# A change to a kernel

A Trainium2 kernel in raw Bass. Each change is traced through the code before it is run; then its result is given, and at the end why.

## The inputs

From the reference program:

~~~python
kernel_name = 'mk_prb_d2_jaxref_r8_62faa0'
~~~

The reference program's inputs, by name, type and shape:

~~~text
L0_attn_encoding: float32 [4, 1024, 128]
L0_attn_R: float32 [128, 128]
L0_ffn_gate_w: float32 [16, 128]
L0_ffn_w_gate: float32 [16, 128, 64]
L0_ffn_w_up: float32 [16, 128, 64]
L0_ffn_w_down: float32 [16, 64, 128]
L0_ffn_ws_gate: float32 [128, 64]
L0_ffn_ws_up: float32 [128, 64]
L0_ffn_ws_down: float32 [64, 128]
L1_attn_w_q: float32 [128, 128]
L1_attn_s_q: float32 []
L1_attn_b_q: float32 [128]
L1_attn_w_k: float32 [128, 128]
L1_attn_s_k: float32 []
L1_attn_b_k: float32 [128]
L1_attn_w_v: float32 [128, 128]
L1_attn_s_v: float32 []
L1_attn_b_v: float32 [128]
L1_attn_w_o: float32 [128, 128]
L1_attn_s_o: float32 []
L1_attn_b_o: float32 [128]
L1_ffn_g1: float32 [128]
L1_ffn_g2: float32 [128]
L1_ffn_w_down: float32 [128, 64]
L1_ffn_wq: float32 [64, 64]
L1_ffn_wk: float32 [64, 64]
L1_ffn_wv: float32 [64, 64]
L1_ffn_w_up: float32 [64, 128]
L1_ffn_router_w: float32 [128, 8]
L1_ffn_w1: float32 [8, 128, 256]
L1_ffn_w2: float32 [8, 256, 128]
L1_ffn_w3: float32 [8, 128, 256]
~~~

## The kernel

This version passes the check below. Parts that the changes do not touch are left out, as marked.

~~~python
from contextlib import ExitStack
import numpy as np
import concourse.bass as bass
from concourse import mybir
F32 = mybir.dt.float32
BF16 = mybir.dt.bfloat16
ALU = mybir.AluOpType
ACT = mybir.ActivationFunctionType
AX_X = mybir.AxisListType.X
P = 128
B, S, D = 4, 1024, 128
T = S // P
HALF = 512
HEADS = 16
PARTS = 3
HD = 8
HF = HD + 1
HDC = 4
HFC = HDC + 1
ROWS = PARTS * PARTS * HF
ROWSC = PARTS * PARTS * HFC
GH = 4
GROUPS = HEADS // GH
GR = GH * PARTS * HF
GRC = GH * PARTS * HFC
CW = P // GH
OC = GH * HF
# ... lines 28 to 30 left out
L = 64
# ... lines 32 to 72 left out
class Steps:
    def __init__(self, eng, sem, base):
        self.eng, self.sem, self.base, self.n = eng, sem, base, 0
    def done(self, ins):
        ins.then_inc(self.sem, 1)
        self.n += 1
    def wait(self):
        self.eng.wait_ge(self.sem, self.base + self.n)
def build(nc, h):
    with ExitStack() as ctx:
# ... lines 83 to 99 left out
        cos = const_f[:, P + OC:P + OC + 2 * T].rearrange("p (t f) -> p t f", f=2)
        sin = const_f[:, P + OC + 2 * T:P + OC + 4 * T].rearrange("p (t f) -> p t f", f=2)
# ... lines 102 to 125 left out
        res = sb("res", S)
        qkv = sb("qkv", 3 * S)
        buf = sb("buf", T * S)
        q_parts = sb("q_parts", T * HEADS * PARTS * HF, BF16)
        k_parts = sb("k_parts", T * HEADS * PARTS * HF, BF16)
# ... lines 131 to 133 left out
        o_sb = sb("o_sb", S)
# ... lines 135 to 138 left out
        rstd_c = sb("rstd_c", T)
# ... lines 140 to 143 left out
        rsum_g = sb("rsum_g", T * GH)
        nmax0 = sb("nmax0", T)
        sum0 = sb("sum0", T)
        rsum = sb("rsum", T)
        routes = sb("routes", T * PARTS * CW, BF16)
        slot = lambda n: buf[:, n * S:(n + 1) * S]
        p0 = [slot(0), slot(1)]
        pT0 = slot(2)
        encR = slot(3)
        sg = [slot(4)[:, 0:HALF], slot(4)[:, HALF:]]
        gu = [slot(5)[:, 0:HALF], slot(5)[:, HALF:]]
        hid = [slot(6)[:, 0:HALF], slot(6)[:, HALF:]]
        yT = slot(7)
        routeT = kT[:, 0:S]
# ... lines 158 to 165 stand in the diff
        heads_out, heads_outT = q_tok, k_tok
        heads_c = v_tok[:, 0:T * L]
        heads_cT = slot(5)[0:L, :]
        xn0 = qT[:, 2 * S:4 * S].bitcast(F32)
        x0 = kT[:, 2 * S:4 * S].bitcast(F32)
        k_rest = slot(7)
        mT = k_tok[:, 0:HALF].bitcast(BF16)
        v_c = k_tok[:, HALF:]
        q_parts_c, k_parts_c = x_b[:].bitcast(BF16), xnT[:].bitcast(BF16)
        PC = T * GROUPS * GRC
        qpc = q_parts_c[:, 0:PC].rearrange("p (n a d) -> p n a d", a=PARTS, d=HFC)
        kpc = k_parts_c[:, 0:PC].rearrange("p (n a d) -> p n a d", a=PARTS, d=HFC)
        q_turn_c, k_turn_c = q_parts[0:GR, 0:S], q_parts[0:GR, S:2 * S]
        qp = q_parts[:].rearrange("p (n a d) -> p n a d", a=PARTS, d=HF)
        kp = k_parts[:].rearrange("p (n a d) -> p n a d", a=PARTS, d=HF)
        heads4 = lambda ap: ap.rearrange("p (t n d) -> p t n d", t=T, d=HD)
        turned4 = turned.rearrange("p (t n d) -> p t n d", t=T, d=HDC)
        v_st = v_ones[:].rearrange("p (k j c) -> p k j c", j=GH, c=CW)
        mp = m_parts[:].rearrange("p (t j a) -> p t j a", a=PARTS, j=GH)
        rt = routes[:].rearrange("p (t a e) -> p t a e", a=PARTS, e=CW)
# ... lines 186 to 192 stand in the diff
        ps = [ctx.enter_context(nc.psum_tensor(f"ps{n}", [P, S], F32)) for n in range(4)]
        names = """first_in weights_in x_in out_stored setup_done var0_ready std0_ready var_ready std_ready
# ... lines 195 to 201 stand in the diff
        s = {n: sem(n) for n in names}
        block = ctx.enter_context(nc.Block())
# ... lines 204 to 210 stand in the diff
        FRONT = LOGITS + 1
        ROUTES = 5
        AHEAD = 10
        FRONT_PS = 3
        Y_BANK, SPREAD_BANK, LOGIT_BANK = 4, 5, 2
        def front_stages(step):
            count = FRONT + ROUTES - AHEAD
            return [AHEAD + k for k in range(count) if k * 2 * C1 // count == step]
        QKV_BANKS = (0, 1, 2, 3, 6, 7)
        QKV_C_BANKS = (2, 3, 6, 7)
        PIECES = [[(j, t, half, lo, min(lo + HALF, (t + 1) * P if causal else S))
                   for j in range(GH) for t in range(T) for half, lo in enumerate(range(0, (t + 1) * P if causal else S, HALF))]
                  for causal in (False, True)]
        UNITS = [[(kc, j, max(kc * P, half * HALF) if causal else half * HALF, (half + 1) * HALF)
                  for kc in range(T) for j in range(GH) for half in range(2) if not (causal and kc * P >= (half + 1) * HALF)]
                 for causal in (False, True)]
        NP, NU = [len(p) for p in PIECES], [len(u) for u in UNITS]
        UNIT_BANKS = (0, 1, 2), (0, 1)
# ... lines 229 to 234 stand in the diff
        def banks_of_units(kind, last):
            return LAST_BANKS if kind == 1 and last else UNIT_BANKS[kind]
        def piece_bank(kind, g, i):
            if kind == 1 and g > 0:
                return bank((PIECE_BANKS + (MORE_BANK,))[i % 3]), 3
            if kind == 1 or i < EARLY:
# ... lines 241 to 245 left out
        def plan(kind, g):
            todo = [[] for _ in range(NU[kind] + 1)]
            def spread(items, lo, hi):
                for k, item in enumerate(items):
                    todo[lo + k * (hi - lo) // len(items)].append(item)
            first, last = (kind, g) == (0, 0), (kind, g) == (1, GROUPS - 1)
            after = kind if g < GROUPS - 1 else 1
            pieces = [] if last else [("piece", i) for i in range(NP[after])]
            end = [("values", 0), ("values", 1), ("outputs", 0), ("outputs", 1)] if not first else []
# ... lines 255 to 273 left out
        def _(sp):
# ... lines 275 to 284 left out
            for n, (dst, src) in enumerate(loads):
                sp.dma_start(dst, src).then_inc(s["first_in" if n < N_FIRST else "weights_in"], 16)
            def store(b):
                sp.wait_ge(s["out_ready"], CREDIT + b + 1)
                sp.dma_start(out_view[bass.ds(b, 1)].rearrange("b p t d -> (b p) t d"),
                             res[:].rearrange("p (t d) -> p t d", d=D)).then_inc(s["out_stored"], 16)
            def max_rows(b):
                for kind, features in enumerate((HF, HFC)):
                    a = 2 * b + kind
                    with sp.Fori(0, GROUPS) as g:
                        sp.wait_ge(s["mt_ready"], a * GROUPS + g + 1)
                        for j in range(GH):
                            rows = slice(features - 1, features + 2 * PARTS * features, PARTS * features)
                            sp.dma_start(qT[rows, bass.ds((g * GH + j) * S, S)], mT[j * PARTS:(j + 1) * PARTS, :]).then_inc(s["m_rows"], 16)
# ... lines 299 to 306 left out
            sp.wait_ge(s["out_stored"], 16 * B + 16)
        @block.gpsimd
        def _(pool):
            with pool.Fori(0, B) as b:
                for kind, (ready, values, hd) in enumerate(((1, v_tok, HD), (2, v_c, HDC))):
                    a = 2 * b + kind
                    with pool.Fori(0, GROUPS) as g:
                        pool.wait_ge(s["left_done"], (2 * b + ready) * 2 * (PARTS - 1))
                        pool.wait_ge(s["pv_done"], CREDIT + (a * GROUPS + g) * T)
                        pool.tensor_copy(v_st[:, :, :, 0:hd], values.rearrange("p (t n) -> p t n", t=T)
                                         [:, :, bass.ds(g * GH * hd, GH * hd)].rearrange("p t (j c) -> p t j c", c=hd)).then_inc(s["v_staged"], 1)
        @block.vector
        def _(dve):
            dve.memset(v_ones[:], 0.0).then_inc(s["max_done"], CREDIT)
            dve.memset(routes[:], 0.0).then_inc(s["pv_done"], CREDIT)
            dve.memset(kp[:, :, 1:, HD:HF], 0.0).then_inc(s["norm_done"], CREDIT)
            dve.memset(kp[:, :, 0, HD:HF], 1.0).then_inc(s["kc_ready"], CREDIT)
            dve.memset(nmax0[:], 0.0).then_inc(s["out_ready"], CREDIT)
            dve.memset(tops[:, 0:T], 0.0).then_inc(s["out_stored"], 16)
            dve.memset(tops[:, T:], 0.0).then_inc(s["stack_ready"], CREDIT)
            dve.wait_ge(s["max_done"], CREDIT)
            dve.wait_ge(s["pv_done"], CREDIT)
            dve.memset(rt[:, :, 0, E0:E0 + 1], 1.0).then_inc(s["setup_done"], 1)
            dve.memset(v_st[:, :, :, HD:HF], 1.0).then_inc(s["setup_done"], 1)
            dve.wait_ge(s["first_in"], 16 * N_FIRST)
            def tiles(ap):
                return ap.rearrange("p (t c) -> p t c", t=T)
            def half_statistics(st, src, half):
                for t in range(half * T // 2, (half + 1) * T // 2):
                    st.done(dve.bn_stats(stats[:, 6 * t:6 * t + 6], src[:, t * D:(t + 1) * D]))
            def statistics(st, src):
                half_statistics(st, src, 0)
                half_statistics(st, src, 1)
                join_statistics(st)
            def join_statistics(st):
                st.wait()
                even, odd = field[:, :, 1], field[:, :, 4]
                st.done(dve.tensor_tensor(means, even, odd, ALU.add))
                st.done(dve.tensor_tensor(apart, even, odd, ALU.subtract))
                st.done(dve.tensor_tensor(variances, field[:, :, 2], field[:, :, 5], ALU.add))
                st.wait()
                st.done(dve.tensor_scalar(means, means, 0.5, None, ALU.mult))
                st.done(dve.scalar_tensor_tensor(apart, apart, 0.25, apart, ALU.mult, ALU.mult))
                st.wait()
                st.done(dve.scalar_tensor_tensor(variances, variances, 1.0 / D, apart, ALU.mult, ALU.add))
                st.wait()
            field = stats[:].rearrange("p (t k) -> p t k", k=6)
            means, variances, apart = (mv[:, n * T:(n + 1) * T] for n in range(3))
            def inverse_deviation(st, root_done, count, dst=rstd):
                dve.wait_ge(s[root_done], count)
                st.done(dve.reciprocal(dst[:], var[:]))
                st.wait()
            def variance(st, done):
                join_statistics(st)
                dve.tensor_scalar(var[:], variances, EPS, None, ALU.add).then_inc(s[done], 1)
# ... lines 362 to 367 left out
            def top2(st, score, experts, rev, scale, eps, steps=range(ROUTES)):
                n = T * experts
                view = lambda k: small[:, k * T * E0:k * T * E0 + n].rearrange("p (t e) -> p t e", e=experts)
                eq, key, hot1, left = view(2), view(3), view(4), view(5)
# ... lines 372 to 374 left out
                def best(src, value):
                    st.done(dve.tensor_reduce(value, src, AX_X, ALU.max))
                    st.wait()
                    st.done(dve.tensor_tensor(eq, src, wide(value), ALU.is_equal))
                    st.wait()
                    st.done(dve.tensor_tensor(key, eq, order, ALU.mult))
                def first_of_equals(hot):
                    st.done(dve.tensor_reduce(col(4), key, AX_X, ALU.max))
                    st.wait()
                    st.done(dve.tensor_tensor(hot, key, wide(col(4)), ALU.is_equal))
                for step in steps:
                    st.wait()
                    if step == 0:
                        best(score, col(2))
                    elif step == 1:
                        first_of_equals(hot1)
                        st.wait()
# ... lines 392 to 394 left out
                    elif step == 3:
                        first_of_equals(eq)
                        st.wait()
                        st.done(dve.tensor_tensor(hot1, hot1, eq, ALU.add))
                        st.done(dve.scalar_tensor_tensor(col(5), col(2), eps, col(3), ALU.add, ALU.add))
                        st.wait()
                        st.done(dve.tensor_tensor(key, hot1, score, ALU.mult))
                        st.done(dve.reciprocal(col(6), col(5)))
                    else:
                        st.done(dve.scalar_tensor_tensor(left, key, scale, wide(col(6)), ALU.mult, ALU.mult))
                        st.wait()
                        for part in range(PARTS):
# ... lines 407 to 412 left out
                            st.wait()
                            st.done(dve.tensor_tensor(left, left, dst, ALU.subtract))
                            st.wait()
            def mixture(b, base, chunks, hid_rows, beside=None, first_half=None):
                route_steps = steps_of_routes(beside) if beside is not None else None
                for n in range(2 * chunks):
# ... lines 419 to 421 left out
                    dve.tensor_tensor(gu[n % 2][0:m, :], sg[n % 2][0:m, :], ps[n % 2][0:m, HALF:], ALU.mult).then_inc(s["gu_ready"], 1)
# ... lines 423 to 426 left out
                    dve.tensor_tensor(hid[n % 2][0:m, :], gu[n % 2][0:m, :], bank(SPREAD_BANK)[0:m, :], ALU.mult).then_inc(s["hid_ready"], 1)
# ... lines 428 to 434 left out
            def front(b, stage):
# ... lines 436 to 449 left out
                elif TILES <= stage < LOGITS and part == 2:
                    dve.wait_ge(s["p0_ready"], b * T + t + 1)
                    st.done(dve.reciprocal(rsum[:, t:t + 1], sum0[:, t:t + 1]))
                    st.wait()
                    dve.wait_ge(s["o0_psum"], b * T + t + 1)
                    dve.scalar_tensor_tensor(x0[:, t * D:(t + 1) * D], ps[FRONT_PS][:, 0:D], rsum[:, t:t + 1],
                                             x_b[:, t * D:(t + 1) * D], ALU.mult, ALU.add).then_inc(s["o0_used"], 1)
            LN_STEPS = 14
            def front_routes(b, step, st):
                e0, score = small[:, 0:T * E0], small[:, T * E0:2 * T * E0]
                if step == 0:
                    dve.wait_ge(s["e_ready"], 2 * b + 1)
                    st.done(dve.tensor_scalar(e0, e0, 1.0, None, ALU.add))
                    st.wait()
# ... lines 464 to 469 left out
            def batch(b, last):
                st = Steps(dve, s["dve_steps"], b * DVE_STEPS)
                def left_of(kind, part):
                    n = 2 * b + kind
                    for u, (src, left, parts) in enumerate(splits(kind)):
                        dve.wait_ge(s["part_done"], 2 * (PARTS * n + part) + u + 1)
                        if part:
                            dve.wait_ge(s["left_done"], 2 * ((PARTS - 1) * n + part - 1) + u + 1)
                        dve.tensor_tensor(left, left if part else src, parts(part), ALU.subtract).then_inc(s["left_done"], 1)
# ... lines 479 to 484 left out
                def maxima(kind, g):
                    G = (2 * b + kind) * GROUPS + g
                    ms = Steps(dve, s["m_steps"], G * M_STEPS)
                    dve.wait_ge(s["max_done"], CREDIT + pieces_before(b, kind, g) + NP[kind])
                    m, r = nm[:, 0], m_rest[:].rearrange("p (t j) -> p t j", j=GH)
                    two = T // 2 if kind == 1 else 0
                    ms.done(dve.tensor_tensor(m[:, two:], m[:, two:], nm[:, 1, two:], ALU.min))
                    ms.wait()
                    ms.done(dve.tensor_copy(mp[:, :, :, 0], m))
                    ms.wait()
                    ms.done(dve.tensor_tensor(r, m, mp[:, :, :, 0], ALU.subtract))
                    ms.wait()
                    ms.done(dve.tensor_copy(mp[:, :, :, 1], r))
                    ms.wait()
                    ms.done(dve.tensor_tensor(r, r, mp[:, :, :, 1], ALU.subtract))
                    ms.wait()
                    assert ms.n == M_STEPS
                    dve.tensor_copy(mp[:, :, :, 2], r).then_inc(s["m_split"], 1)
                    dve.wait_ge(s["mt_psum"], G + 1)
                    dve.tensor_copy(mT[0:MR, :], piece_bank(kind, g, NP[kind])[0][0:MR, :].bitcast(BF16)).then_inc(s["mt_ready"], 1)
                def stack_keys(g, m):
                    dve.wait_ge(s["kc_psum"], (b * GROUPS + g) * TURNS + m + 1)
                    if m == 0:
                        dst, src = k_turn_c, side_bank(g, "k", m)[0:GR, :].bitcast(BF16)
                    else:
# ... lines 510 to 521 stand in the diff
                            stack_keys(how[0], how[1])
                        elif what == "outputs" and how[0] == 1:
                            outputs(G - 1, *((g - 1, kind) if step > 0 else (GROUPS - 1, 0)))
# ... lines 525 to 532 stand in the diff
                        beside(0, g, 1)
                    beside(0, GROUPS - 1, GROUPS - 1)
                    for g in range(GROUPS):
                        beside(1, g, g)
                    if following is not None:
                        front(following, 0)
                        front(following, 1)
                    outputs((2 * b + 2) * GROUPS - 1, GROUPS - 1, 1)
                def outputs(G, g, kind):
                    hd, dst = ((HD, heads_out), (HDC, heads_c))[kind]
                    dve.wait_ge(s["ot_psum"], G + 1)
                    o = bank(SIDE_BANK)[:, 0:T * OC].rearrange("p (t j c) -> p t j c", j=GH, c=HF)
                    inv = rsum_g[:].rearrange("p (t j) -> p t j", j=GH)
                    dve.reciprocal(inv, o[:, :, :, HD]).then_inc(s["rsum_done"], 1)
                    dve.wait_ge(s["rsum_done"], G + 1)
                    dst = tiles(dst)[:, :, bass.ds(g * GH * hd, GH * hd)].rearrange("p t (j d) -> p t j d", d=hd)
                    dve.tensor_tensor(dst, o[:, :, :, 0:hd], inv.unsqueeze(3).to_broadcast([P, T, GH, hd]), ALU.mult).then_inc(s["norm_done"], 1)
                def residual0(half):
                    tok = slice(half * HALF, (half + 1) * HALF)
                    dve.wait_ge(s["ytok_psum"], 3 * b + half + 1)
                    dve.wait_ge(s["o0_used"], b * T + T)
                    st.done(dve.tensor_tensor(x1[:, tok], x0[:, tok], ps[FRONT_PS][:, tok], ALU.add))
                    st.wait()
                    half_statistics(st, x1, half)
                mixture(b, 0, C0, lambda c: P if c < C0 - 1 else M0, first_half=lambda: residual0(0))
                residual0(1)
                variance(st, "var_ready")
                inverse_deviation(st, "std_ready", 3 * b + 1)
                normalise(x1, xn, "tok_ready")
                st.done(dve.tensor_tensor(var[:], rstd[:], rstd[:], ALU.mult))
                st.wait()
                st.done(dve.tensor_tensor(var[:], var[:], variances, ALU.mult))
                st.wait()
                dve.tensor_scalar(var[:], var[:], EPS, None, ALU.add).then_inc(s["var_ready"], 1)
                st.done(dve.memset(qp[:, :, :, HD:HF], 0.0))
                for t in range(T):
                    dve.wait_ge(s["qkv_psum"], T * b + t + 1)
                    for n, dst in enumerate((q_tok, k_tok, v_tok)):
                        ins = dve.scalar_tensor_tensor(dst[:, t * D:(t + 1) * D], bank(QKV_BANKS[t % len(QKV_BANKS)])[:, n * D:(n + 1) * D], scale4[:, n:n + 1],
                                                       bias4[:, n * D:(n + 1) * D], ALU.mult, ALU.add)
                    ins.then_inc(s["qkv_used"], 1)
                dve.wait_ge(s["qkv_used"], T * b + T)
                left_of(0, 0)
# ... lines 576 to 610 stand in the diff
                st.wait()
                statistics(st, res)
                st.done(dve.tensor_tensor(var[:], means, means, ALU.mult))
                st.wait()
                dve.scalar_tensor_tensor(var[:], var[:], EPS, variances, ALU.add, ALU.add).then_inc(s["var_ready"], 1)
                if not last:
                    front(b + 1, 7)
                inverse_deviation(st, "std_ready", 3 * b + 3)
                for t in range(T):
                    ins = dve.scalar_tensor_tensor(q_tok[:, t * D:(t + 1) * D], res[:, t * D:(t + 1) * D], rstd[:, t:t + 1], g2[:],
                                                   ALU.mult, ALU.mult)
                    if t % (T // 2) == T // 2 - 1:
                        ins.then_inc(s["tok_ready"], 1)
                st.done(dve.scalar_tensor_tensor(x1[:], ps[2][:], scale4[:, 3:4], x1[:], ALU.mult, ALU.add))
                st.wait()
                st.done(dve.tensor_tensor(tiles(x1[:]), tiles(x1[:]), bias4[:, 3 * D:4 * D].unsqueeze(1).to_broadcast([P, T, D]), ALU.add))
                st.wait()
                st.done(dve.tensor_tensor(x1[:], x1[:], res[:], ALU.add))
                z = small[:, 0:T * E1].rearrange("p (t e) -> p t e", e=E1)
                prob = small[:, T * E0:T * E0 + T * E1].rearrange("p (t e) -> p t e", e=E1)
                wide1 = lambda c: c.unsqueeze(2).to_broadcast([P, T, E1])
# ... lines 632 to 634 left out
                st.wait()
                dve.tensor_tensor(z, logits, wide1(tops[:, 0:T]), ALU.subtract).then_inc(s["shift1_ready"], 1)
                dve.wait_ge(s["e_ready"], 2 * b + 2)
                st.done(dve.tensor_reduce(tops[:, T:2 * T], z, AX_X, ALU.add))
                st.wait()
                st.done(dve.reciprocal(tops[:, 0:T], tops[:, T:2 * T]))
                st.wait()
                st.done(dve.tensor_tensor(prob, z, wide1(tops[:, 0:T]), ALU.mult))
                st.wait()
# ... lines 644 to 647 left out
                dve.wait_ge(s["ytok_psum"], 3 * b + 3)
                dve.tensor_tensor(res[:], x1[:], ps[1][:], ALU.add).then_inc(s["out_ready"], 1)
# ... lines 650 to 656 left out
            dve.tensor_scalar(w_down[:], w_down[:], g1[:, 0:1], None, ALU.mult).then_inc(s["setup_done"], 1)
# ... lines 658 to 661 left out
        def _(act):
# ... lines 663 to 695 left out
            def mixture(b, which, base, chunks, hid_rows, beside=None):
                for n in range(2 * chunks):
                    m = hid_rows(n % chunks)
                    act.wait_ge(s["gu_psum"], STEPS * b + base + n + 1)
                    act.activation(sg[n % 2][0:m, :], ps[n % 2][0:m, 0:HALF], ACT.Silu).then_inc(s["sg_ready"], 1)
# ... lines 701 to 708 left out
            def leave(b, which, half):
                act.wait_ge(s["down_done"], STEPS * b + (half + 1) * (C0, C1)[which] + (0, 2 * C0)[which])
                act.activation(yT[:, half * HALF:(half + 1) * HALF], bank(Y_BANK), ACT.Copy).then_inc(s["y_ready"], 1)
            def routes_out(b, n):
                act.wait_ge(s["rt_psum"], 2 * b + n + 1)
                act.activation(routeT[0:PARTS * CW, :], bank(SPREAD_BANK)[0:PARTS * CW, :].bitcast(BF16), ACT.Copy).then_inc(s["rt_ready"], 1)
            def batch(b, last):
                def part_of(kind, part):
                    n = 2 * b + kind
                    if part == 0:
                        act.wait_ge(s[("qkv_used", "turned_ready")[kind]], (b + 1) * (T, 1)[kind])
                    for u, (src, left, parts) in enumerate(splits(kind)):
                        if part:
                            act.wait_ge(s["left_done"], 2 * ((PARTS - 1) * n + part - 1) + u + 1)
                        act.activation(parts(part), left if part else src, ACT.Copy).then_inc(s["part_done"], 1)
                def stacks(g):
                    for n in range(2 + 2 * GH):
                        act.wait_ge(s["stack_psum"], (b * GROUPS + g) * (2 + 2 * GH) + n + 1)
                        src = ps[n % 2 * 2]
                        if n < 2:
                            act.activation((q_turn, k_turn)[n], src[0:GR, 0:HALF].bitcast(BF16), ACT.Copy).then_inc(s["stack_ready"], 1)
                        else:
                            act.activation((qT, kT)[n % 2][:, bass.ds((g * GH + n // 2 - 1) * S, S)], src[:],
                                           ACT.Copy).then_inc(s["stack_ready"], 1)
                def stack_queries(g, m):
                    act.wait_ge(s["qc_psum"], (b * GROUPS + g) * TURNS + m + 1)
                    if m == 0:
                        dst, src = q_turn_c, side_bank(g, "q", m)[0:GR, :].bitcast(BF16)
                    else:
                        at = g * GH * S + (m - 1) * HALF
                        dst, src = qT[:, at:at + HALF], side_bank(g, "q", m)
                    act.activation(dst, src, ACT.Copy).then_inc(s["qc_ready"], 1)
                def outputs(G):
                    act.wait_ge(s["pv_done"], CREDIT + (G + 1) * T)
                    act.activation(o_sb[:], ps[2][:], ACT.Copy).then_inc(s["o_evac"], 1)
                def group(kind, g, step):
                    G = (2 * b + kind) * GROUPS + g
                    first = (b * GROUPS + g) * NU[kind]
                    todo = plan(kind, step)
                    banks = banks_of_units(kind, step == GROUPS - 1)
                    for i, (kc, j, lo, hi) in enumerate(UNITS[kind]):
                        for what, *how in todo[i]:
                            if what == "stack" and how[2] == "q":
# ... lines 752 to 757 stand in the diff
                        if j == 0:
                            act.wait_ge(s["pv_done"], CREDIT + G * T + kc - 1)
                        act.activation(slot(kc % 2 * GH + j)[:, lo:hi], bank(banks[i % len(banks)])[:, 0:hi - lo], ACT.Exp,
                                       scale=SCALES[kind]).then_inc(s[P_READY[kind]], 1)
                SCALES = float(1.0 / np.sqrt(np.float32(HD))), float(1.0 / np.sqrt(np.float32(HDC)))
                def attentions():
# ... lines 764 to 771 left out
                root(b, 0)
                root(b, 1)
                evacuate(b, 0, xnT)
                act.wait_ge(s["ct_psum"], b + 1)
                act.activation(cT[0:L, :], ps[2][0:L, :], ACT.Copy).then_inc(s["ct_ready"], 1)
                for part in range(PARTS):
# ... lines 778 to 784 stand in the diff
                if not last:
                    front(b + 1, 2)
                    front(b + 1, 3)
                evacuate(b, 2, heads_cT, L)
                if not last:
                    front(b + 1, 4)
# ... lines 791 to 806 left out
        def _(pe):
# ... lines 808 to 858 left out
            def mixture(b, which, base, chunks, hid_rows, wg, wu, wd, spread, xT, beside=None):
                def down(n):
                    half, c = n // chunks, n % chunks
                    m = hid_rows(c)
                    if c == 0 and half == 1:
                        pe.wait_ge(s["y_ready"], 4 * b + 2 * which + 1)
# ... lines 865 to 867 left out
                def back(first, end):
                    pe.wait_ge(s["y_ready"], 4 * b + 2 * which + end * 2 // T)
                    for t in range(first, end):
                        ins = pe.transpose(ps[(FRONT_PS, 1)[which]][:, t * P:(t + 1) * P], yT[:, t * P:(t + 1) * P], ident_f)
                    ins.then_inc(s["ytok_psum"], 1)
                for n in range(2 * chunks):
# ... lines 874 to 876 left out
                    if n == 1 and which == 0:
                        pe.wait_ge(s["out_ready"], CREDIT + b)
                    pe.matmul(ps[n % 2][0:m, 0:HALF], wg[:, c * P:c * P + m], xT[:, tok], start=True, stop=True)
                    pe.matmul(ps[n % 2][0:m, HALF:], wu[:, c * P:c * P + m], xT[:, tok], start=True, stop=True).then_inc(s["gu_psum"], 1)
# ... lines 881 to 887 left out
                    pe.matmul(bank(SPREAD_BANK)[0:m, :], spread(c, m), routeT[0:PARTS * CW, tok], start=True, stop=True).then_inc(s["spread_psum"], 1)
# ... lines 889 to 892 left out
            def batch(b, last):
# ... lines 894 to 898 left out
                def stacks(g, n):
                    pe.wait_ge(s["stack_ready"], (b * GROUPS + g) * (2 + 2 * GH) + n - 1 + CREDIT)
# ... lines 901 to 909 left out
                def stacks_c(g, m, side):
                    count = (b * GROUPS + g) * TURNS + m
                    late = 1 if g == 0 and m >= 2 else 0
                    if side == "q":
                        if m >= 1 or g >= 1:
                            pe.wait_ge(s["qc_ready"], count - late)
                        if g >= 1:
                            pe.wait_ge(s["kc_ready"], count + CREDIT)
                        parts, pick, turned_parts, done = q_parts_c, pick_qc, q_turn_c, "qc_psum"
                    else:
                        if g >= 1:
                            pe.wait_ge(s["qc_ready"], count + 1)
                        else:
                            pe.wait_ge(s["kc_ready"], count - late + CREDIT)
# ... lines 924 to 933 left out
                def piece(kind, g, i):
# ... lines 935 to 937 left out
                    if i >= gone and not (kind == 0 and i == EARLY):
                        pe.wait_ge(s["max_done"], CREDIT + pieces_before(b, kind, g) + i - gone + 1)
# ... lines 940 to 971 left out
                def outputs(G, half):
                    if half == 0:
                        pe.wait_ge(s["norm_done"], CREDIT + G)
# ... lines 975 to 979 left out
                def group(kind, g, step):
# ... lines 981 to 985 left out
                    for i in range(NU[kind] + 1):
                        if i == 1:
                            pe.wait_ge(s["m_rows"], 16 * GH * (G + 1))
                            if (kind, step) == (0, GROUPS - 1):
                                pe.wait_ge(s["qc_ready"], b * GROUPS * TURNS + TURNS)
                                pe.wait_ge(s["kc_ready"], b * GROUPS * TURNS + TURNS + CREDIT)
# ... lines 992 to 996 left out
                        for what, *how in todo[i]:
                            if what == "values":
                                values(*before, T - 1, how[0])
                            elif what == "outputs":
                                outputs(G - 1, how[0])
                            elif what == "stack":
                                if how[1:] == [0, "q"] and how[0] > 0:
                                    pe.wait_ge(s["norm_done"], CREDIT + G)
                                if how == [0, 1, "k"]:
                                    pe.wait_ge(s["mt_ready"], G + 1)
                                stacks_c(*how)
                            elif what == "piece":
                                if how[0] == 0:
                                    pe.wait_ge(s["mt_ready"], G + 1)
                                if how[0] == 0 and after == 1:
                                    pe.wait_ge(s["qc_ready"], (b * GROUPS + later + 1) * TURNS)
                                    pe.wait_ge(s["kc_ready"], (b * GROUPS + later + 1) * TURNS + CREDIT)
                                if how[0] == EARLY and after == 0 and step > 0:
                                    pe.wait_ge(s["norm_done"], CREDIT + G)
                                piece(after, later, how[0])
                            else:
                                maxima(after, later)
                def attentions():
                    pe.wait_ge(s["part_done"], 2 * PARTS * (2 * b + 1))
                    each = 2 + 2 * GH
# ... lines 1022 to 1028 stand in the diff
                            pe.wait_ge(s["stack_ready"], CREDIT + b * GROUPS * each + 2 * j + 4)
                        piece(0, 0, i)
                        while out - 8 < (GROUPS * each - 8) * (i + 1) // NP[0]:
                            stacks(out // each, out % each)
# ... lines 1033 to 1042 stand in the diff
                    values(1, GROUPS - 1, T - 1, 0)
                    values(1, GROUPS - 1, T - 1, 1)
                mixture(b, 0, 0, C0, lambda c: P if c < C0 - 1 else M0, wg0, wu0, wd0,
                        lambda c, m: sel0[0:PARTS * CW, c * P:c * P + m], xnT)
                def turned_tile(n, t):
                    if t % (T // 2) == 0:
                        pe.wait_ge(s["tokT_ready"], 8 * b + 2 * n + t * 2 // T + 1)
                turn(xn, ready="tok_ready", count=4 * b)
                for t in range(T):
                    if t < 2:
                        pe.wait_ge(s["tokT_ready"], 8 * b + t + 1)
                    if t >= len(QKV_BANKS):
                        pe.wait_ge(s["qkv_used"], T * b + t - len(QKV_BANKS) + 1)
                    pe.matmul(bank(QKV_BANKS[t % len(QKV_BANKS)])[:, 0:3 * D], xnT[:, t * P:(t + 1) * P], wqkv[:], start=True, stop=True).then_inc(s["qkv_psum"], 1)
                    if t == 1:
                        for half in range(2):
                            ins = pe.matmul(ps[2][0:L, half * HALF:(half + 1) * HALF], w_down[:], xnT[:, half * HALF:(half + 1) * HALF],
                                            start=True, stop=True)
                        ins.then_inc(s["ct_psum"], 1)
                pe.wait_ge(s["ct_ready"], b + 1)
                pe.wait_ge(s["qkv_used"], T * b + T)
                for t in range(T):
                    ins = pe.matmul(bank(QKV_C_BANKS[t // 2])[:, t % 2 * 3 * L:(t % 2 + 1) * 3 * L], cT[0:L, t * P:(t + 1) * P], wqkv1[0:L, :],
                                    start=True, stop=True)
                ins.then_inc(s["qkv_c_psum"], 1)
# ... lines 1068 to 1079 left out
                pe.wait_ge(s["norm_done"], CREDIT + (2 * b + 2) * GROUPS)
# ... lines 1081 to 1140 left out
~~~

## The check

Each version is built for the chip and then run in the instruction-level simulator with its race detector on. The run must end, and the outputs must be finite and agree with the reference within bounds. A version can fail by a data race, a semaphore race, a deadlock, NaN or inf, wrong values, a read of memory that it has not written, or a refusal by the build. The simulator fills memory that was never written with NaN and refuses most reads of bytes that still belong to an earlier tile. The race detector takes semaphore waits and drains, with what follows from them, as order. Queue order serves between TensorE's matmuls and transposes, except in the row-tile case below; on another engine it does not order a compute instruction's write after an earlier compute instruction's read, whatever the distance. It also counts as data races, when nothing orders them, two engines on one PSUM bank and 32-partition quadrant, reads included; two matmuls from different row tiles of one tiling mode into one bank and quadrant; and two Pool instructions in which different Q7 cores both read or both write the same 16 partitions, the cores being counted from each operand's start partition. A wait on an engine's compute instruction covers its earlier compute instructions. Most reads of SBUF or PSUM bytes last written under another tensor's name are refused, padding included.

## Change 1, to the kernel above

~~~diff
--- before.py
+++ after.py
@@ -158,8 +158,10 @@
         tT = qT[:, 0:2 * S].bitcast(F32)
         rest = slot(0)
         small = slot(1)[:, 0:6 * T * E0]
-        spin_a, spin_b = slot(1), slot(2)
-        cT, qk_c, turned = slot(3), slot(4), slot(5)
+        cT, qk_c = slot(3), res[:]
+        parts_room, parts_room_k = q_parts[:].bitcast(F32), k_parts[:].bitcast(F32)
+        turned, rest_c = parts_room[:, 0:S], parts_room[:, S:S + T * HEADS * HDC]
+        spin_a, spin_b, k_rest_c = (parts_room_k[:, n * HALF:(n + 1) * HALF] for n in range(3))
         q_turn = slot(6)[0:GR, 0:HALF].bitcast(BF16)
         k_turn = slot(6)[0:GR, HALF:].bitcast(BF16)
         q_tok, k_tok, v_tok = (qkv[:, n * S:(n + 1) * S] for n in range(3))
@@ -186,7 +188,8 @@
         def splits(kind):
             hd = (HD, HDC)[kind]
             sources = (heads4(q_tok), heads4(k_tok)) if kind == 0 else (turned4[:, :, 0:HEADS, :], turned4[:, :, HEADS:, :])
-            left = [ap[:, 0:HEADS * T * hd].rearrange("p (t n d) -> p t n d", t=T, d=hd) for ap in (rest, k_rest)]
+            left = [ap[:, 0:HEADS * T * hd].rearrange("p (t n d) -> p t n d", t=T, d=hd)
+                    for ap in ((rest, k_rest), (rest_c, k_rest_c))[kind]]
             parts = [lambda part, to=to: to[:, :, part, 0:hd].rearrange("p (t n) d -> p t n d", t=T)
                      for to in ((qp, kp), (qpc, kpc))[kind]]
             return list(zip(sources, left, parts))
@@ -195,7 +198,7 @@
         x_norm_ready xT_psum xT_ready tok_ready tokT_psum tokT_ready
         encr_psum encr_ready s0_psum max0_ready p0_ready pt_psum pt_ready o0_psum o0_used
         logit_psum shift1_ready e_ready route_ready rt_psum rt_ready gu_psum spread_psum sg_ready gu_ready hid_ready down_done
-        y_ready ytok_psum out_ready qkv_psum qkv_used ct_psum ct_ready qkv_c_psum turned_ready part_done left_done
+        y_ready ytok_psum out_ready qkv_psum qkv_used ct_psum ct_ready qkv_c_psum qkv_c_used turned_ready part_done left_done
         stack_psum stack_ready qc_psum qc_ready kc_psum kc_ready
         s_psum max_done m_steps m_split mt_psum mt_ready m_rows st_psum st_psum_causal p_ready p_ready_causal pv_done o_evac ot_psum
         norm_done v_staged proj_psum dve_steps front_steps rsum_done""".split()
@@ -204,7 +207,7 @@
         N_FIRST = 4
         N_WEIGHTS = 17
         CREDIT = 2
-        DVE_STEPS = 91
+        DVE_STEPS = 90
         FRONT_STEPS = 45
         M_STEPS = 5
         TURN_X, ENCODE, TILES, LOGITS = 2, 3, 4, 4 + 3 * T
@@ -229,6 +232,7 @@
         PIECE_BANKS, MORE_BANK = (6, 7), 2
         LAST_BANKS = (0, 1, 2) + PIECE_BANKS
         SIDE_BANK = 3
+        CAUSAL_FROM, CAUSAL_LEFT, CAUSAL_PARTS = 12, (44, 56), (34, 46, 60)
         PRELUDE, EARLY = 10, 12
         def bank(n):
             return ps[n // 2][:, n % 2 * HALF:(n % 2 + 1) * HALF]
@@ -510,12 +514,47 @@
                         at = g * GH * S + (m - 1) * HALF
                         dst, src = kT[:, at:at + HALF], side_bank(g, "k", m)
                     dve.tensor_scalar(dst, src, 1.0, None, ALU.mult).then_inc(s["kc_ready"], 1)
+                def rotate(step):
+                    pairs = qk_c.rearrange("p (t n f two) -> p t n f two", t=T, n=2 * HEADS, two=2)
+                    turned_pairs = turned.rearrange("p (t n f two) -> p t n f two", t=T, n=2 * HEADS, two=2)
+                    left4 = spin_a.rearrange("p (t n f) -> p t n f", t=T, f=2)
+                    right4 = spin_b.rearrange("p (t n f) -> p t n f", t=T, f=2)
+                    over = lambda c: c.unsqueeze(2).to_broadcast([P, T, 2 * HEADS, 2])
+                    out_half, what = divmod(step, 3)
+                    first, second, op = ((cos, sin, ALU.subtract), (sin, cos, ALU.add))[out_half]
+                    st.wait()
+                    if what == 0:
+                        st.done(dve.tensor_tensor(left4, pairs[:, :, :, :, 0], over(first), ALU.mult))
+                    elif what == 1:
+                        st.done(dve.tensor_tensor(right4, pairs[:, :, :, :, 1], over(second), ALU.mult))
+                    else:
+                        ins = dve.tensor_tensor(turned_pairs[:, :, :, :, out_half], left4, right4, op)
+                        if out_half == 0:
+                            st.done(ins)
+                        else:
+                            ins.then_inc(s["turned_ready"], 1)
+                def causal_constants():
+                    dve.wait_ge(s["stack_ready"], CREDIT + (b + 1) * GROUPS * (2 + 2 * GH))
+                    st.done(dve.memset(qpc[:, :, :, HDC:HFC], 0.0))
+                    st.done(dve.memset(q_parts_c[:, PC:PC + GR - GRC], 0.0))
+                    st.done(dve.memset(k_parts_c[:, PC:PC + GR - GRC], 0.0))
+                    st.done(dve.memset(kpc[:, :, 0, HDC:HFC], 1.0))
+                    st.done(dve.memset(kpc[:, :, 1:, HDC:HFC], 0.0))
+                def prepare_causal(i):
+                    if i == CAUSAL_FROM:
+                        causal_constants()
+                    elif CAUSAL_FROM < i <= CAUSAL_FROM + 18 and (i - CAUSAL_FROM) % 3 == 0:
+                        rotate((i - CAUSAL_FROM) // 3 - 1)
+                    elif i in CAUSAL_LEFT:
+                        left_of(1, CAUSAL_LEFT.index(i))
                 def beside(kind, g, step):
                     G = (2 * b + kind) * GROUPS + g
                     after, later = (kind, g + 1) if step < GROUPS - 1 else (1, 0)
                     for what, *how in sum(plan(kind, step), []):
                         if what == "piece":
                             piece(after, later, how[0])
+                            if (kind, step) == (0, 0):
+                                prepare_causal(how[0])
                         elif what == "maxima":
                             maxima(after, later)
                         elif what == "stack" and how[2] == "k":
@@ -525,8 +564,6 @@
                 def attentions(following):
                     for i in range(NP[0]):
                         piece(0, 0, i)
-                        if i in (8, 28):
-                            left_of(1, (8, 28).index(i))
                     maxima(0, 0)
                     beside(0, 0, 0)
                     with dve.Fori(1, GROUPS - 1) as g:
@@ -576,35 +613,19 @@
                 left_of(0, 1)
                 inverse_deviation(st, "std_ready", 3 * b + 2, rstd_c)
                 dve.wait_ge(s["qkv_c_psum"], b + 1)
-                st.done(dve.memset(qpc[:, :, :, HDC:HFC], 0.0))
-                st.done(dve.memset(q_parts_c[:, PC:PC + GR - GRC], 0.0))
-                st.done(dve.memset(k_parts_c[:, PC:PC + GR - GRC], 0.0))
-                st.done(dve.memset(kpc[:, :, 0, HDC:HFC], 1.0))
-                st.done(dve.memset(kpc[:, :, 1:, HDC:HFC], 0.0))
+                dve.wait_ge(s["out_stored"], 16 * b + 16)
                 for t in range(T):
                     src = bank(QKV_C_BANKS[t // 2])[:, t % 2 * 3 * L:(t % 2 + 1) * 3 * L]
                     st.done(dve.tensor_scalar(qk_c[:, t * 2 * L:(t + 1) * 2 * L], src[:, 0:2 * L], rstd_c[:, t:t + 1], None, ALU.mult))
-                    st.done(dve.tensor_scalar(v_c[:, t * L:(t + 1) * L], src[:, 2 * L:3 * L], rstd_c[:, t:t + 1], None, ALU.mult))
-                st.wait()
-                pairs = qk_c.rearrange("p (t n f two) -> p t n f two", t=T, n=2 * HEADS, two=2)
-                turned_pairs = turned.rearrange("p (t n f two) -> p t n f two", t=T, n=2 * HEADS, two=2)
-                left4 = spin_a[:, 0:S // 2].rearrange("p (t n f) -> p t n f", t=T, f=2)
-                right4 = spin_b[:, 0:S // 2].rearrange("p (t n f) -> p t n f", t=T, f=2)
-                over = lambda c: c.unsqueeze(2).to_broadcast([P, T, 2 * HEADS, 2])
-                for out_half, (first, second, op) in enumerate(((cos, sin, ALU.subtract), (sin, cos, ALU.add))):
-                    st.done(dve.tensor_tensor(left4, pairs[:, :, :, :, 0], over(first), ALU.mult))
-                    st.done(dve.tensor_tensor(right4, pairs[:, :, :, :, 1], over(second), ALU.mult))
-                    st.wait()
-                    ins = dve.tensor_tensor(turned_pairs[:, :, :, :, out_half], left4, right4, op)
-                    if out_half == 0:
+                    ins = dve.tensor_scalar(v_c[:, t * L:(t + 1) * L], src[:, 2 * L:3 * L], rstd_c[:, t:t + 1], None, ALU.mult)
+                    if t < T - 1:
                         st.done(ins)
-                        st.wait()
-                ins.then_inc(s["turned_ready"], 1)
+                    else:
+                        ins.then_inc(s["qkv_c_used"], 1)
                 attentions(None if last else b + 1)
                 if not last:
                     front(b + 1, 4)
                 dve.wait_ge(s["proj_psum"], 2 * b + 2)
-                dve.wait_ge(s["out_stored"], 16 * b + 16)
                 st.done(dve.tensor_tensor(res[:], xn[:], ps[1][:], ALU.add))
                 if not last:
                     front(b + 1, 6)
@@ -752,6 +773,8 @@
                                 stack_queries(how[0], how[1])
                             elif what == "outputs" and how[0] == 0:
                                 outputs(G - 1)
+                        if (kind, step) == (0, 0) and i in CAUSAL_PARTS:
+                            part_of(1, CAUSAL_PARTS.index(i))
                         act.wait_ge(s[ST_PSUM[kind]], first + i + 1)
                         if (kind, step, i) == (1, GROUPS - 1, NU[1] // 3) and not last:
                             front(b + 1, 1)
@@ -778,7 +801,6 @@
                     part_of(0, part)
                 stacks(0)
                 for g in range(1, GROUPS):
-                    part_of(1, g - 1)
                     stacks(g)
                 attentions()
                 evacuate(b, 1, heads_outT)
@@ -1022,7 +1044,7 @@
                     out = 8
                     for n in range(out):
                         stacks(0, n)
-                    pe.wait_ge(s["turned_ready"], b + 1)
+                    pe.wait_ge(s["qkv_c_used"], b + 1)
                     for i in range(NP[0]):
                         j = PIECES[0][i][0]
                         if i == 0 or PIECES[0][i - 1][0] < j:
@@ -1033,10 +1055,10 @@
                             out += 1
                     maxima(0, 0)
                     pe.wait_ge(s["stack_ready"], CREDIT + (b + 1) * GROUPS * each)
-                    pe.wait_ge(s["part_done"], 2 * PARTS * (2 * b + 2))
                     group(0, 0, 0)
                     with pe.Fori(1, GROUPS - 1) as g:
                         group(0, g, 1)
+                    pe.wait_ge(s["part_done"], 2 * PARTS * (2 * b + 2))
                     group(0, GROUPS - 1, GROUPS - 1)
                     for g in range(GROUPS):
                         group(1, g, g)
~~~

### Trace

1. The diff, hunk by hunk.
   - Views: `qk_c` moves to `res`. `turned` and `rest_c` move into `q_parts`. `spin_a`, `spin_b` and `k_rest_c` move into `k_parts`.
   - `splits`: kind 1 uses `rest_c` and `k_rest_c`.
   - New semaphore `qkv_c_used`; `DVE_STEPS` goes from 91 to 90; new `CAUSAL_*` constants.
   - DVE: new `rotate`, `causal_constants` and `prepare_causal`, run beside the pieces of (0,0). The `left_of(1, ...)` calls leave `attentions`.
   - DVE batch: the five memsets and the rotation leave the preamble, and the `out_stored` wait moves up.
   - ACT: `part_of(1, ...)` moves into group (0,0) after units 34, 46 and 60.
   - PE: waits `qkv_c_used` instead of `turned_ready`; its `part_done` wait moves to just before `group(0, GROUPS - 1, ...)`.

2. Sizes. `q_parts` and `k_parts` hold 8·16·3·9 = 3456 bf16 each, which is 1728 fp32. `turned` takes 0..1023 and `rest_c` 1024..1535. The spins and `k_rest_c` take 0..511, 512..1023 and 1024..1535. All fit. `qk_c` needs 8·128 = 1024 columns of `res`, exactly S. Bitcasts keep the tensor's name.

3. Does the step count agree with 90? The old block had 5 memsets, 16 copies and 5 rotation steps, 26 in all. The new one has 15 copies (the last increments `qkv_c_used`), 5 memsets and steps 0 to 4 of `rotate`, 25 in all. The difference is one, as the constant says. Everything sits in `beside(0, 0, 0)`, outside the `Fori`.

4. Is `res` free when `qk_c` is written? `dve.wait_ge(s["out_stored"], 16 * b + 16)` now precedes the copies. At b = 0 the setup credit of 16 meets it. At b = 1 the store of batch 0 brings 32. The store's place within the SP loop is left out. The later write of `res` follows `proj_psum`, long after the rotation's readers, which `part_done` waits already cover.

5. Are the PSUM banks of the causal projection released? PE waits `qkv_c_used` at b + 1 before the pieces. The last copy from (2,3,6,7) carries that increment, and a wait on it covers the earlier copies. Closed.

6. Rotation order. `rotate(0)` runs `st.wait()` after all counted copies. `rotate(2)` waits for both products before reading them. `rotate(3)` overwrites `spin_a` only after `rotate(2)` has signalled. `rotate(5)` increments `turned_ready`, on which ACT's `part_of(1, 0)` waits. No hazard there.

7. Can the interleave lock? NP[0] = NU[0] = 4·8·2 = 64. DVE does the constants after piece 12, rotations after 15 to 30, and subtractions after 44 and 56. ACT copies before units 34, 46 and 60. ACT at unit 34 needs PE to have issued piece 30 of the next group. The unit assigned to it in `plan` is left out, so this cannot be settled; a roughly even spread would place it early enough. DVE at 44 then needs ACT at 34, and ACT at 46 needs DVE at 44, consistent in direction.

8. Do the new tenants of `q_parts` and `k_parts` collide with their readers in batch 0? `causal_constants` waits `stack_ready` for CREDIT + (b+1)·40, so all four stackings are evacuated and PE has finished reading the parts. Later `q_turn_c` and `k_turn_c` overwrite `turned`; their transposes come after PE's `part_done` wait at 6·(2b+2), and the last part follows both subtractions. Batch 0 is ordered.

9. What must survive in these buffers until batch 1? For `q_parts`, the column HD is renewed each batch by `st.done(dve.memset(qp[:, :, :, HD:HF], 0.0))`. For `k_parts`, the printed writes of column HD are `dve.memset(kp[:, :, 1:, HD:HF], 0.0)` and `dve.memset(kp[:, :, 0, HD:HF], 1.0)`, both in the DVE setup before the batches. ACT's `part_of(0, ...)` writes only `to[:, :, part, 0:hd]` with hd = 8, leaving column 8 untouched. Is there a renewal in the diff? `causal_constants` sets `kpc`, which lies in `xnT`, not `kp`. The printed lines from the qp memset through `left_of(0, 0)` and on to the copies contain none for `kp`.

10. Which constants are lost? They sit at bf16 index n·27 + a·9 + 8. The spins cover bf16 0..2047 and `k_rest_c` 2048..3071, so for n from 0 to about 112 nearly every constant is overwritten in batch 0. Index 8 (n = 0, a = 0) should be 1.0 and becomes the low half of fp32 word 4 of `spin_a`. Index 17 (a = 1) should be 0 and becomes the high half of word 8. The positions alternate between low and high halves.

11. The effect in batch 1. `stacks` turns `k_parts` into `kT` for the scores, whose extra key column of 1 multiplies the row that `max_rows` writes into `qT`. Before that row arrives, the extra query column is 0. The low half of an arbitrary fp32 product is close to 16 arbitrary bits; read as bf16, the exponent field is all ones about once in 256. The spins hold about 2048/9 = 227 such positions per partition, roughly half of them low halves. Over 128 partitions that is about 14,500 values and some 55 NaN or inf patterns. A zero query times NaN or inf is NaN in the matmul, so it reaches the scores, the exponentials and the outputs. Finite garbage in the remaining positions would make the scores wrong too.

12. Is it a refused read instead? The bytes were written under `k_parts` itself, so neither the unwritten nor the other-name rule applies. As step 8 shows for batch 0, the accesses are ordered, and batch 1 begins after PE and ACT have passed them, so no race is visible.

13. Weighing. The schedule in step 7 leaves a small risk of a hang in batch 0. The loss of the `kp` constants is met on every schedule from batch 1 on. Low-half bit patterns make NaN or inf the expected form, ahead of plain wrong values.

Verdict before the run: it produces NaN or inf (chance of passing: 5 in 100).

### Result

The version produced NaN or inf.

~~~text
NonfiniteError: ps2 has 16 nan elements, 0.014467592592592591%
~~~

## Trying a fix

Steps 9 to 11 found it. 16 NaN at 0.0144676% means 110592 values, which is 108 by 1024: the bf16 view `src[0:GR, 0:HALF]` of `ps[2]`, where `stacks` leaves the turned keys. A repair has to rewrite both `kp` constants in every batch, after the spins' last readers and before `qkv_used` releases the parts.

~~~diff
--- before.py
+++ after.py
@@ -208,5 +208,5 @@
         N_WEIGHTS = 17
         CREDIT = 2
-        DVE_STEPS = 90
+        DVE_STEPS = 92
         FRONT_STEPS = 45
         M_STEPS = 5
@@ -603,4 +603,6 @@
                 dve.tensor_scalar(var[:], var[:], EPS, None, ALU.add).then_inc(s["var_ready"], 1)
                 st.done(dve.memset(qp[:, :, :, HD:HF], 0.0))
+                st.done(dve.memset(kp[:, :, 0, HD:HF], 1.0))
+                st.done(dve.memset(kp[:, :, 1:, HD:HF], 0.0))
                 for t in range(T):
                     dve.wait_ge(s["qkv_psum"], T * b + t + 1)
~~~

The constants return in each batch beside the `qp` memset, whose readers wait through `qkv_used` and `part_done`. The last reads of `spin_a`, `spin_b` and `k_rest_c` precede PE's `part_done` wait, on which later DVE waits rest. Two counted steps raise `DVE_STEPS` to 92, and no space is added. Batch 0 evidently ran, so the interleave does not lock. What remains is a hidden race on `res` or in left-out lines. Chance of passing: 85 in 100.

The patched version passed the check.

The run confirms that renewing both `kp` constants in each batch closes the fault, and that no lock or race showed behind it; the patched version was not run on a chip. The patch cures the fault. It gives up no overlap and no part of the change, adding only two counted DVE steps per batch. "A repair has to rewrite both `kp` constants in every batch" was too strict: scratch kept off those bytes, as in the passing kernel, would need no rewrite. The setup memsets of `kp` now matter for their credits alone. "Batch 0 evidently ran" was an inference, since the message names no batch; the pass settles that the interleave does not lock.

## Why change 1 failed

The deciding rule comes from the code: constants that a batch overwrites with scratch must be written again before a later batch reads them. The passing kernel was protected because its spins were `slot(1), slot(2)` and its `k_rest` was `slot(7)`, so nothing but `0:hd` of `k_parts` was written after the setup. A chip would be harmed too, because the lost ones and zeros enter its scores (not run).

The trace in hindsight. Two clauses of step 1 are false. ACT's `part_of(1, ...)` stands before the `ST_PSUM` wait of units 34, 46 and 60, so it runs before those units and not after them, and `prepare_causal` runs beside the pieces of (0,1), which `beside(0, 0, 0)` takes; step 7 has both right. Step 3's "Everything" is too wide: the 15 copies stand before `attentions`, and only the memsets and `rotate` sit in `beside(0, 0, 0)`. None of these points touches the verdict, which steps 9 and 10 decided. The recounts hold: 26 old steps against 25 new, 64 pieces and 64 units.

Step 11 carried the NaN on to the scores and outputs. The message shows it earlier, at the `ps2` evacuation into `k_turn`, before `kT` is built from it; the rest of that path was not run.

Step 4 left the store's place open and step 7 left `plan` open, both on left-out lines. The patched version passes with the same interleave and the same `out_stored` wait, so the hang feared in step 7 does not occur there.

To carry over. When scratch is moved into a buffer that also holds constants written once in setup, list every byte the per-batch writers do not renew and check whether the scratch covers it before the next batch reads it.
